# A change to a kernel

A Trainium2 kernel in raw Bass. Each change is traced through the code before it is run; then its result is given, and at the end why.

## The inputs

From the reference program:

~~~python
kernel_name = 'mk_gnn_resnorm_d1_gnn_r16_65e711'
~~~

The reference program's inputs, by name, type and shape:

~~~text
x: float32 [3125, 128]
src: int32 [100000]
dst: int32 [100000]
L0_gnn_ln1_g: float32 [2, 128]
L0_gnn_ln1_b: float32 [2, 128]
L0_gnn_Wl: float32 [2, 128, 256]
L0_gnn_bl: float32 [2, 256]
L0_gnn_Wr: float32 [2, 128, 256]
L0_gnn_br: float32 [2, 256]
L0_gnn_att: float32 [2, 2, 128]
L0_gnn_gat_b: float32 [2, 256]
L0_gnn_proj_W: float32 [2, 256, 128]
L0_gnn_proj_b: float32 [2, 128]
L0_gnn_ln2_g: float32 [2, 128]
L0_gnn_ln2_b: float32 [2, 128]
L0_gnn_W1: float32 [2, 128, 512]
L0_gnn_b1: float32 [2, 512]
L0_gnn_W2: float32 [2, 512, 128]
L0_gnn_b2: float32 [2, 128]
~~~

## The kernel

This version passes the check below. Parts that the changes do not touch are left out, as marked.

~~~python
from contextlib import ExitStack
from functools import partial
import concourse.bass as bass
from concourse import mybir
F32 = mybir.dt.float32
BF16 = mybir.dt.bfloat16
I32 = mybir.dt.int32
I16 = mybir.dt.int16
ALU = mybir.AluOpType
ACT = mybir.ActivationFunctionType
AX = mybir.AxisListType.X
P = 128
N, D, H, L, MLP, E = 3125, 128, 2, 2, 512, 100000
HD = H * D
EPS = 1e-5
SLOPE = 0.2
K = 2
UE = K * P
NU = -(-E // UE)
W = 32
HW = H * W
# ... lines 22 to 28 stand in the diff
TABW = 512
TJ = -(-E // (P * P))
EFULL = (TJ - 1) * P * P
ETILES = (E - EFULL) // P
EREST = E - EFULL - ETILES * P
NUP = TJ * P // K
RC = D + 2
XC = HD + H
MASK = 2.0 ** 100
FLOOR = -1e19
FRESH = -1e20
UT = 5
assert NT % UT == 0 and GROUPS % 2 == 1 and 2 * HALVES * RING <= TABW
def gnn(nc, x, src, dst, ln1_g, ln1_b, Wl, bl, Wr, br, att, gat_b, proj_W, proj_b, ln2_g, ln2_b, W1, b1,
        W2, b2, out):
    table = nc.dram_tensor("table", (NT * P, H * RC), F32, kind="Internal").ap()
    xr_split = nc.dram_tensor("xr_split", (3, NT * P, XC), BF16, kind="Internal").ap()
    edges_d = [nc.dram_tensor(f"edges_d{i}", (NUP, UE), I32, kind="Internal").ap() for i in range(2)]
    rel_d = nc.dram_tensor("rel_d", (TABW * UE,), I16, kind="Internal").ap()
    tabs_d = nc.dram_tensor("tabs_d", (TABW,), I32, kind="Internal").ap()
    fresh_d = nc.dram_tensor("fresh_d", (TABW,), F32, kind="Internal").ap()
    with ExitStack() as ctx:
        def sb(name, shape, dt):
            return ctx.enter_context(nc.sbuf_tensor(name, shape, dt))
        ident = sb("ident", [P, P], F32)
        ones = sb("ones", [P, P], F32)
        win_col = sb("win_col", [3 * W, 1], F32)
        src_t = sb("src_t", [P, TABW, K], I32)
        rel_s = sb("rel_s", [P, TABW // P, UE], F32)
        mask_sel = sb("mask_sel", [3 * W, HW], BF16)
        fresh = sb("fresh", [HW, TABW], F32)
        tab_b = sb("tab_b", [1, TABW], I32)
        tab_b0 = sb("tab_b0", [1, TABW], I32)
        flag_row = sb("flag_row", [1, TABW], I32)
        next_w = sb("next_w", [P, 1], F32)
        back_w = sb("back_w", [P, 1], F32)
# ... lines 65 to 71 stand in the diff
        xr3 = sb("xr3", [3 * W, NB, XC], BF16)
        psum_z = [ctx.enter_context(nc.psum_tensor(f"psum{i}", [P, 512], F32)) for i in range(8)]
        sems = []
        def end_phase():
            nc.gpsimd.dma_reset(range(sems[0].num, sems[-1].num + 1))
            nc.gpsimd.sem_clear(range(sems[0].num, sems[-1].num + 1))
            nc.all_engine_barrier()
            sems.clear()
        names = [0]
        def scratch(build, *args):
            names[0] += 1
            with ExitStack() as inner:
                def sbi(name, shape, dt):
                    return inner.enter_context(nc.sbuf_tensor(f"{name}_{names[0]}", shape, dt))
                with ExitStack() as si:
                    def semi(name):
                        sems.append(si.enter_context(nc.semaphore(f"{name}_{names[0]}")))
                        return sems[-1]
                    build(nc, sbi, semi, psum_z, *args)
                    end_phase()
        scratch(setup, dict(x=x, src=src, dst=dst, edges_d=edges_d, tabs_d=tabs_d, fresh_d=fresh_d, ident=ident,
                            ones=ones, mask_sel=mask_sel, win_col=win_col, src_t=src_t, rel_s=rel_s, fresh=fresh,
                            tab_b0=tab_b0, flag_row=flag_row, next_w=next_w, back_w=back_w, n_pass_t=n_pass_t,
                            eps_t=eps_t, xs=xs))
        n_pass = nc.values_load(n_pass_t[0:1, 0:1], min_val=1, max_val=NB)
        wlr = sb("wlr", [P, 2 * HD], F32)
        blr = sb("blr", [P, 2 * HD], F32)
        att_row = sb("att_row", [P, HD], F32)
        att08 = sb("att08", [P, HD], F32)
        gcol = sb("gcol", [P, 4], F32)
        gat_col = sb("gat_col", [P, H], F32)
        b1_col = sb("b1_col", [P, 4], F32)
        pw = sb("pw", [P, H, P], F32)
        w1 = sb("w1", [P, MLP], F32)
        w2 = sb("w2", [P, MLP // P, P], F32)
        pb_row = sb("pb_row", [P, P], F32)
        b2_row = sb("b2_row", [P, P], F32)
        wts = dict(wlr=wlr, blr=blr, att_row=att_row, gcol=gcol, gat_col=gat_col, b1_col=b1_col, pw=pw, w1=w1,
# ... lines 110 to 116 stand in the diff
        with nc.Fori(0, L) as layer:
            scratch(project_nodes, wts, st, layer)
            with nc.Fori(0, n_pass) as _:
                scratch(lay_out_steps, st)
                scratch(edge_pass, st)
            scratch(update_nodes, wts, st)
        scratch(finish, st, x, out)
def setup(nc, sb, sem, ps, g):
    lists_in = sem("lists_in")
    pads = sem("pads")
    consts = sem("consts")
    id_zero = sem("id_zero")
    rows_out = sem("rows_out")
    marks = sem("marks")
    spread = sem("spread")
    units_ready = sem("units_ready")
    steps_in = sem("steps_in")
    src_cast = sem("src_cast")
# ... lines 135 to 140 left out
    J = TABW // P
    dst_d = sb("dst_d", [P, TJ, P], I32)
    nxt_d = sb("nxt_d", [P, TJ, P], I32)
    src_d = sb("src_d", [P, TJ, P], I32)
# ... lines 145 to 147 left out
    last_i = sb("last_i", [1, NU], I32)
    last_b = sb("last_b", [1, NU], I32)
# ... lines 150 to 157 left out
    lin = sb("lin", [P, J], F32)
    stair_b = sb("stair_b", [P, 2 * J], F32)
    diff = sb("diff", [P, J], F32)
    first = sb("first", [P, J], F32)
# ... lines 162 to 165 left out
    unit_i = sb("unit_i", [P, J], I32)
    win_i = sb("win_i", [P, J], I32)
    zero_row = sb("zero_row", [1, TABW], F32)
    src_s = sb("src_s", [P, J, UE], I32)
    dst_s = sb("dst_s", [P, J, UE], I32)
    src_sf = sb("src_sf", [P, J, UE], F32)
    xs, src_t = g["xs"], g["src_t"]
    NFULL = N // P
    LISTS = 16 * 13
    with nc.Block() as block:
        @block.sync
        def _(sp):
# ... lines 178 to 191 left out
            sp.dma_start(xs[:, 0:NFULL, :], g["x"][0:NFULL * P, :].rearrange("(t p) d -> p t d", p=P)
                         ).then_inc(lists_in, 16)
            sp.dma_start(xs[0:N - NFULL * P, NFULL, :], g["x"][NFULL * P:N, :]).then_inc(lists_in, 16)
            sp.wait_ge(lists_in, LISTS)
            for r, t in enumerate((src_d, dst_d)):
                sp.dma_start(g["edges_d"][r].rearrange("u (k p) -> (u k) p", k=K).rearrange("(j c) p -> c j p", c=P),
# ... lines 198 to 205 left out
            sp.dma_start(g["fresh"][:, :], g["fresh_d"].partition_broadcast(HW)).then_inc(tabs_in, 16)
            sp.wait_ge(tabs_in, 32)
        @block.gpsimd
        def _(pool):
# ... lines 210 to 212 left out
            pool.memset(xs[:, NFULL, :], 0.0).then_inc(pads, 1)
            pool.memset(g["ident"][:, :], 0.0).then_inc(id_zero, 1)
            pool.memset(g["ones"][:, :], 1.0).then_inc(consts, 1)
            pool.memset(g["eps_t"][:, :], EPS).then_inc(consts, 1)
            pool.memset(zero_row[:, :], 0.0).then_inc(consts, 1)
            pool.wait_ge(id_zero, 1)
            pool.affine_select(out=g["ident"][:, :], in_=g["ident"][:, :], compare_op=ALU.not_equal, fill=1.0,
# ... lines 220 to 222 left out
            pool.affine_select(out=g["mask_sel"][0:W, :], in_=g["mask_sel"][0:W, :], compare_op=ALU.not_equal,
                               fill=MASK, base=0, pattern=[[0, H], [-1, W]], channel_multiplier=1
                               ).then_inc(consts, 1)
            for q in range(3):
                pool.wait_ge(consts, 5 + q)
                pool.iota(g["win_col"][W * q:W * q + W, :], [[0, 1]], base=0, channel_multiplier=1,
# ... lines 229 to 236 left out
            for r, t in enumerate((src_s, dst_s)):
                for j in range(J):
                    pool.indirect_dma_start(t[:, j, :], None, g["edges_d"][r],
                                            bass.IndirectOffsetOnAxis(ap=unit_i[:, j:j + 1], axis=0)
# ... lines 241 to 243 left out
        def _(v):
# ... lines 245 to 255 left out
            link(v.tensor_scalar(last_b[:, :], last_i[:, :], W.bit_length() - 1, None, ALU.arith_shift_right))
            link(v.tensor_copy(key[:, :], last_b[:, :]))
            link(v.tensor_tensor(key[:, :], key[:, :], unit_no[:, :], ALU.add))
            v.memset(key[0:1, NU - 1:NU], float(NU + NB - 2)).then_inc(marks, 1)
            link(v.tensor_scalar(prev_no[:, :], step_no[:, :], -1.0, None, ALU.add))
            v.wait_ge(spread, 1)
            link(v.tensor_scalar(flag[:, :], ps[1][:, 0:1], 1.0, None, ALU.min))
            link(v.tensor_scalar(keep[:, :], flag[:, :], -1.0, 1.0, ALU.mult, ALU.add))
            for j in range(2 * J):
                no = step_no if j < J else prev_no
                link(v.tensor_scalar(junk[:, j, :], ps[0][:, 0:NU], no[:, j % J:j % J + 1], 0.0, ALU.is_lt, ALU.add,
                                     accum_out=cnt[:, j:j + 1]))
            link(v.tensor_tensor(stair_b[:, 0:J], step_no[:, :], cnt[:, 0:J], ALU.subtract))
            link(v.tensor_tensor(stair_b[:, J:2 * J], prev_no[:, :], cnt[:, J:2 * J], ALU.subtract))
            link(v.tensor_scalar(stair_b[:, :], stair_b[:, :], float(NB - 1), None, ALU.min))
            link(v.tensor_scalar(lin[:, :], step_no[:, :], float(NU), flag[:, 0:1], ALU.min, ALU.mult))
            link(v.scalar_tensor_tensor(unit_f[:, :], cnt[:, 0:J], keep[:, 0:1], lin[:, :], ALU.mult, ALU.add))
            v.tensor_copy(unit_i[:, :], unit_f[:, :]).then_inc(units_ready, 1)
            link(v.tensor_scalar(win_f[:, :], stair_b[:, 0:J], keep[:, 0:1], None, ALU.mult))
            v.tensor_copy(win_i[:, :], win_f[:, :]).then_inc(tabs_ready, 1)
            link(v.tensor_tensor(diff[:, :], stair_b[:, 0:J], stair_b[:, J:2 * J], ALU.is_gt))
            link(v.tensor_scalar(first[:, :], step_no[:, :], 0.0, keep[:, 0:1], ALU.is_equal, ALU.max))
            link(v.tensor_tensor(diff[:, :], diff[:, :], first[:, :], ALU.mult))
            v.tensor_scalar(fresh_f[:, :], diff[:, :], FRESH, None, ALU.mult).then_inc(tabs_ready, 1)
            link(v.tensor_scalar(base_f[:, :], win_f[:, :], float(W), None, ALU.mult))
            link(v.tensor_scalar(g["next_w"][:, :], flag[:, :], -float(W), None, ALU.mult))
            link(v.tensor_scalar(g["back_w"][:, :], flag[:, :], float(NB * W), None, ALU.mult))
            link(v.tensor_scalar(g["flag_row"][:, :], zero_row[:, :], flag[0:1, 0:1], None, ALU.add))
            link(v.tensor_scalar(g["n_pass_t"][:, :], flag[0:1, 0:1], float(NB - 1), 1.0, ALU.mult, ALU.add))
            v.wait_ge(steps_in, 16 * 2 * J)
            v.tensor_copy(src_sf[:, :, :], src_s[:, :, :]).then_inc(src_cast, 1)
            for j in range(J):
                v.tensor_scalar(g["rel_s"][:, j, :], dst_s[:, j, :], base_f[:, j:j + 1], g["next_w"][:, 0:1],
                                ALU.subtract, ALU.subtract).then_inc(chain, 1)
            for j in range(J):
                for t in range(K):
                    c = j * K + t
                    v.wait_ge(turned, c + 1)
                    v.tensor_copy(src_t[:, P * j:P * j + P, t], ps[2 + c % 2][:, 0:P]).then_inc(copied, 1)
        @block.tensor
        def _(pe):
            pe.wait_ge(consts, 10)
            pe.wait_ge(marks, 2)
            pe.matmul(ps[0][:, 0:NU], g["ones"][0:1, :], key[:, :], start=True, stop=True)
            pe.matmul(ps[1][:, 0:1], g["ones"][:, :], uns[:, :], start=True, stop=True).then_inc(spread, 1)
            pe.wait_ge(src_cast, 2)
            for c in range(J * K):
                if c >= 2:
                    pe.wait_ge(copied, c - 1)
                pe.transpose(ps[2 + c % 2][:, 0:P], src_sf[:, c // K, c % K * P:c % K * P + P], g["ident"][:, :]
                             ).then_inc(turned, 1)
def hold(eng, semaphore, value, gate=None):
    if isinstance(value, int) and value <= 0:
        return
    eng.wait_ge(semaphore, value)
    if gate is not None:
        eng.sem_inc(gate)
def turns(eng, body):
    body(0)
    with eng.Fori(1, NT // UT) as g:
        body(g)
def row_bc(ap, n):
    return ap.unsqueeze(2).to_broadcast([ap.shape[0], ap.shape[1], n])
def center(v, link, src3, dst3, sq3, mean):
    link(v.tensor_reduce(mean[:, :], src3[:, :, :], AX, ALU.add))
    link(v.tensor_scalar(mean[:, :], mean[:, :], 1.0 / D, None, ALU.mult))
    link(v.tensor_tensor(dst3[:, :, :], src3[:, :, :], row_bc(mean[:, :], D), ALU.subtract))
def load_weights(sp, w, layer, done):
    l1 = bass.ds(layer, 1)
    loads = [
# ... lines 326 to 333 left out
        (w["pw"][:, :, :], w["proj_W"][l1].rearrange("l (h f) d -> f (l h) d", h=H)),
        (w["w2"][:, :, :], w["W2"][l1].rearrange("l (c f) d -> f (l c) d", f=P)),
        (w["gat_col"][:, :], w["gat_b"][l1].rearrange("l (h f) -> f (l h)", h=H)),
# ... lines 337 to 342 left out
def project_nodes(nc, sb, sem, ps, w, s, layer):
# ... lines 344 to 352 left out
    proj_ready = sem("proj_ready")
    proj_read = sem("proj_read")
    xr_ready = sem("xr_ready")
    hi_ready = sem("hi_ready")
    rest_ready = sem("rest_ready")
    mid_ready = sem("mid_ready")
    row_ready = sem("row_ready")
    split_ready = sem("split_ready")
    row_out = [sem(f"row_out{i}") for i in range(UT)]
    split_out = [sem(f"split_out{i}") for i in range(UT)]
    xr3_in = sem("xr3_in")
    state = sem("state")
    link_s = sem("link_s")
    var = sb("var", [P, NT], F32)
    sq = sb("sq", [P, NT, P], F32)
    xn = sb("xn", [P, UT, P], F32)
    hT = sb("hT", [P, UT, P], F32)
    row = sb("row", [P, UT, H, RC], F32)
# ... lines 371 to 377 stand in the diff
    with nc.Block() as block:
        @block.sync
        def _(sp):
            assert load_weights(sp, w, layer, weights_in) == NWTS
            @partial(turns, sp)
            def _(g):
                for k in range(UT):
                    i = g * UT + k
                    hold(sp, row_ready, i + 1, link_s)
                    sp.dma_start(s["table"][bass.ds(i * P, P), :], row[:, k, :, :].rearrange("p h c -> p (h c)")
                                 ).then_inc(row_out[k], 16)
                    hold(sp, split_ready, i + 1, link_s)
                    sp.dma_start(s["xr_split"][:, bass.ds(i * P, P), :].rearrange("q n c -> n q c"),
                                 split[:, k, :, :]).then_inc(split_out[k], 16)
            for k in range(UT):
                sp.wait_ge(row_out[k], 16 * (NT // UT))
                sp.wait_ge(split_out[k], 16 * (NT // UT))
            for q in range(3):
                sp.dma_start(s["xr3"][W * q:W * q + W, :, :],
                             s["xr_split"][q, 0:NB * W, :].rearrange("(b j) c -> j b c", j=W)).then_inc(xr3_in, 16)
# ... lines 398 to 400 left out
        def _(pool):
            pool.memset(s["acc"][:, :, :], 0.0).then_inc(state, 1)
            pool.memset(row[:, :, :, D:D + 1], 1.0).then_inc(state, 1)
            pool.tensor_copy(s["tab_b"][:, :], s["tab_b0"][:, :]).then_inc(state, 1)
        @block.vector
        def _(v):
# ... lines 407 to 411 left out
            center(v, link, xs, xc, sq, mean)
            v.tensor_copy(mean[:, 0:1], mean[:, 0:1]).then_inc(centered, 1)
            v.wait_ge(squared, 1)
            v.tensor_reduce(var[:, :], sq[:, :, :], AX, ALU.add).then_inc(var_ready, 1)
            v.wait_ge(std_ready, 1)
            link(v.reciprocal(rstd[:, :], rstd[:, :]))
            v.wait_ge(weights_in, NWTS)
            v.wait_ge(state, 3)
            link(v.tensor_scalar(s["att08"][:, :], w["att_row"][:, :], 1.0 - SLOPE, None, ALU.mult))
            base = n[0]
            @partial(turns, v)
            def _(g):
                for k in range(UT):
                    i = g * UT + k
                    v.tensor_scalar(xn[:, k, :], xc[:, bass.ds(i, 1), :].rearrange("p a d -> p (a d)"),
                                    rstd[:, bass.ds(i, 1)], None, ALU.mult).then_inc(xn_ready, 1)
                for k in range(UT):
                    i = g * UT + k
                    hold(v, proj_ready, i + 1)
                    pp = ps[bank_p[k]]
                    hold(v, row_out[k], g * 16)
                    v.tensor_tensor(row[:, k, :, 0:D], pp[:, 0:HD].rearrange("p (h d) -> p h d", h=H),
                                    w["blr"][:, 0:HD].rearrange("p (h d) -> p h d", h=H), ALU.add
                                    ).then_inc(proj_read, 1)
                    hold(v, mid_ready, g * UT)
                    v.tensor_tensor(xrf[:, k, 0:HD], pp[:, HD:2 * HD], w["blr"][:, HD:2 * HD], ALU.add
                                    ).then_inc(proj_read, 1)
                    hold(v, proj_read, 2 * i + 2)
                    for h in range(H):
                        a = w["att_row"][:, h * D:h * D + D]
                        r1 = v.tensor_tensor_reduce(sq[:, 2 * H * k + h, :], row[:, k, h, 0:D], a, SLOPE / D, 0.0, ALU.mult, ALU.add,
                                                    row[:, k, h, D + 1:D + 2])
                        r1.then_inc(row_ready, 1) if h == H - 1 else r1.then_inc(link_s, 1)
                        r2 = v.tensor_tensor_reduce(sq[:, 2 * H * k + H + h, :], xrf[:, k, h * D:h * D + D], a, SLOPE, 0.0, ALU.mult,
                                                    ALU.add, xrf[:, k, HD + h:HD + h + 1])
                        r2.then_inc(xr_ready, 1)
                for k in range(UT):
                    i = g * UT + k
                    hold(v, hi_ready, i + 1)
                    v.tensor_tensor(rest[:, k, :], xrf[:, k, :], split[:, k, 0, :], ALU.subtract
                                    ).then_inc(rest_ready, 1)
                for k in range(UT):
                    i = g * UT + k
                    hold(v, mid_ready, i + 1)
                    v.tensor_tensor(split[:, k, 2, :], rest[:, k, :], split[:, k, 1, :], ALU.subtract
                                    ).then_inc(split_ready, 1)
        @block.scalar
        def _(act):
            act.wait_ge(centered, 1)
            act.activation(sq[:, :, :], xc[:, :, :], ACT.Square).then_inc(squared, 1)
            act.wait_ge(var_ready, 1)
            act.activation(rstd[:, :], var[:, :], ACT.Sqrt, bias=s["eps_t"][:, 0:1], scale=1.0 / D
# ... lines 464 to 466 left out
            def _(g):
                for k in range(UT):
# ... lines 469 to 471 left out
                    act.activation(hT[:, k, :], ps[bank_t[k]][:, 0:P], ACT.Identity, bias=w["gcol"][:, 1:2],
                                   scale=w["gcol"][:, 0:1]).then_inc(h_ready, 1)
                for k in range(UT):
# ... lines 475 to 477 left out
                    act.copy(split[:, k, 0, :], xrf[:, k, :]).then_inc(hi_ready, 1)
                for k in range(UT):
                    i = g * UT + k
                    hold(act, rest_ready, i + 1)
                    act.copy(split[:, k, 1, :], rest[:, k, :]).then_inc(mid_ready, 1)
        @block.tensor
        def _(pe):
            pe.wait_ge(weights_in, NWTS)
            @partial(turns, pe)
            def _(g):
                for k in range(UT + 1):
                    if k < UT:
# ... lines 490 to 493 left out
                        pe.transpose(ps[bank_t[k]][:, 0:P], xn[:, k, :], s["ident"][:, :]).then_inc(xn_turned, 1)
                    if k:
# ... lines 496 to 499 left out
                        pe.matmul(ps[bank_p[j]][:, :], hT[:, j, :], w["wlr"][:, :], start=True, stop=True
                                  ).then_inc(proj_ready, 1)
def lay_out_steps(nc, sb, sem, ps, s):
# ... lines 503 to 505 left out
    with nc.Block() as block:
        @block.vector
        def _(v):
            v.tensor_scalar(s["rel_s"][:, :, :], s["rel_s"][:, :, :], s["next_w"][:, 0:1], None, ALU.add
# ... lines 510 to 517 left out
def edge_pass(nc, sb, sem, ps, s):
    rows_in = [sem(f"rows_in{i}") for i in range(RING)]
    idx_ready = sem("idx_ready")
    rel_in = [sem(f"rel_in{i}") for i in range(2)]
    one_hot_ready = sem("one_hot_ready")
    z_ready = sem("z_ready")
    prods_ready = sem("prods_ready")
    dots_done = sem("dots_done")
    score_ready = sem("score_ready")
    masked = sem("masked")
    top_ready = sem("top_ready")
    top_turned = sem("top_turned")
    unit_max = sem("unit_max")
    new_max = sem("new_max")
    drop_ready = sem("drop_ready")
    max_spread = sem("max_spread")
    shifted = sem("shifted")
    weights_ready = sem("weights_ready")
    sums_ready = sem("sums_ready")
    merged = sem("merged")
    kept = sem("kept")
    begun = sem("begun")
# ... lines 540 to 546 stand in the diff
    dots = sb("dots", [P, 2, K * H], F32)
    score = sb("score", [P, 2, K * H], F32)
    msc = sb("msc", [P, 4, K * H, W], F32)
# ... lines 550 to 591 stand in the diff
                sp.dma_start(relb[:, half, :, :].rearrange("p k e -> p (k e)"),
                             s["rel_d"][bass.ds(first, RING * UE)].partition_broadcast(3 * W)
                             ).then_inc(rel_in[half], 16)
            load(0, 0)
            load(1, RING * UE)
            with sp.Fori(1, HALVES) as h:
                for half in range(2):
                    sp.wait_ge(one_hot_ready, h * 2 * RING + (half - 1) * RING)
                    sp.sem_inc(gate)
                    load(half, (h * 2 + half) * (RING * UE))
            for half in range(2):
                sp.wait_ge(rel_in[half], 16 * HALVES)
        @block.tensor
# ... lines 605 to 642 stand in the diff
                                  stop=False)
                        pe.matmul(lin[:, t * H:t * H + H], sel, xr_b[:, HD:XC], start=False, stop=(t == K - 1))
# ... lines 645 to 666 stand in the diff
                            m = act.activation(prods[:, p, c, :], prods[:, p, c, :], ACT.Identity,
                                               bias=rows[:, kk, t, h, D + 1:D + 2], accum_out=dots[:, p, c:c + 1])
                    m.then_inc(dots_done, 1)
# ... lines 670 to 700 stand in the diff
                                           ALU.max, ALU.mult).then_inc(prods_ready, 1)
# ... lines 702 to 766 stand in the diff
    chain = sem("chain")
    att_ready = sem("att_ready")
    att_turned = sem("att_turned")
    gt_ready = sem("gt_ready")
    proj_ready = sem("proj_ready")
    x_ready = sem("x_ready")
    centered = sem("centered")
    squared = sem("squared")
    var_ready = sem("var_ready")
    std_ready = sem("std_ready")
    xn_ready = sem("xn_ready")
    xn_turned = sem("xn_turned")
    h_ready = sem("h_ready")
    up_ready = sem("up_ready")
    gelu_ready = sem("gelu_ready")
    down_ready = sem("down_ready")
    y_ready = sem("y_ready")
    link_s = sem("link_s")
    rel_back = sem("rel_back")
    q = P // W
    gT = sb("gT", [P, UT, H, P], F32)
    rden = sb("rden", [HW, NBP], F32)
    sq = sb("sq", [P, NT, P], F32)
    var = sb("var", [P, NT], F32)
    xn = sb("xn", [P, UT, P], F32)
    hT = sb("hT", [P, UT, P], F32)
# ... lines 793 to 799 stand in the diff
    def tile(ap, i):
        return ap[:, bass.ds(i, 1), :].rearrange("p a d -> p (a d)")
    with nc.Block() as block:
        @block.vector
        def _(v):
            n = [0]
            def link(ins):
                n[0] += 1
                ins.then_inc(chain, 1)
                v.wait_ge(chain, n[0])
            v.tensor_scalar(s["rel_s"][:, :, :], s["rel_s"][:, :, :], s["back_w"][:, 0:1], None, ALU.add
                            ).then_inc(rel_back, 1)
            link(v.tensor_scalar(rden[:, :], acc[:, :, D], 1e-16, None, ALU.add))
            link(v.reciprocal(rden[:, :], rden[:, :]))
            @partial(turns, v)
            def _(g):
                for k in range(UT):
                    i = g * UT + k
                    v.tensor_tensor(an[:, k, :, :], acc[:, bass.ds(i * q, q), 0:D],
                                    row_bc(rden[:, bass.ds(i * q, q)], D), ALU.mult).then_inc(att_ready, 1)
                for k in range(UT):
                    i = g * UT + k
                    hold(v, proj_ready, i + 1)
                    v.tensor_tensor(tmp[:, k, :], ps[bank2[k]][:, 0:P], w["pb_row"][:, :], ALU.add
                                    ).then_inc(y_ready, 1)
                    hold(v, y_ready, i + 1)
                    v.tensor_tensor(tile(xs, i), tile(xs, i), tmp[:, k, :], ALU.add).then_inc(x_ready, 1)
            v.wait_ge(x_ready, NT)
            center(v, link, xs, xc, sq, mean)
            v.tensor_copy(mean[:, 0:1], mean[:, 0:1]).then_inc(centered, 1)
            v.wait_ge(squared, 1)
            v.tensor_reduce(var[:, :], sq[:, :, :], AX, ALU.add).then_inc(var_ready, 1)
            v.wait_ge(std_ready, 1)
            link(v.reciprocal(rstd[:, :], rstd[:, :]))
            @partial(turns, v)
            def _(g):
                for k in range(UT):
                    i = g * UT + k
                    v.tensor_scalar(xn[:, k, :], tile(xc, i), rstd[:, bass.ds(i, 1)], None, ALU.mult
                                    ).then_inc(xn_ready, 1)
                for k in range(UT):
                    i = g * UT + k
                    hold(v, down_ready, i + 1)
                    v.tensor_tensor(tmp[:, k, :], ps[bank3[k]][:, 0:P], w["b2_row"][:, :], ALU.add
                                    ).then_inc(y_ready, 1)
                    hold(v, y_ready, NT + i + 1)
                    v.tensor_tensor(tile(xs, i), tile(xs, i), tmp[:, k, :], ALU.add).then_inc(x_ready, 1)
        @block.scalar
        def _(act):
            @partial(turns, act)
            def _(g):
                for k in range(UT):
# ... lines 852 to 855 left out
                    t4 = ps[bank[k]][:, 0:q * HW].rearrange("p (q h w) -> p q h w", q=q, h=H)
                    for h in range(H):
# ... lines 858 to 860 left out
            act.activation(sq[:, :, :], xc[:, :, :], ACT.Square).then_inc(squared, 1)
            act.wait_ge(var_ready, 1)
            act.activation(rstd[:, :], var[:, :], ACT.Sqrt, bias=s["eps_t"][:, 0:1], scale=1.0 / D
                           ).then_inc(std_ready, 1)
            @partial(turns, act)
            def _(g):
                for k in range(UT):
                    i = g * UT + k
                    hold(act, xn_turned, i + 1)
                    act.activation(hT[:, k, :], ps[bank[k]][:, 0:P], ACT.Identity, bias=w["gcol"][:, 3:4],
                                   scale=w["gcol"][:, 2:3]).then_inc(h_ready, 1)
                for k in range(UT):
# ... lines 873 to 876 left out
                    for c in range(MLP // P):
                        m = act.activation(ge[:, k, c, :], ps[bank2[k]][:, c * P:c * P + P], ACT.Gelu_apprx_tanh,
# ... lines 879 to 881 left out
        def _(pe):
            @partial(turns, pe)
            def _(g):
                for k in range(UT):
# ... lines 886 to 888 left out
                    for j in range(q):
                        m = pe.transpose(ps[bank[k]][:, j * HW:j * HW + HW], an[:, k, j, :],
                                         s["ident"][0:HW, 0:HW])
                    m.then_inc(att_turned, 1)
                for k in range(UT):
# ... lines 894 to 896 left out
                    for h in range(H):
                        m = pe.matmul(ps[bank2[k]][:, 0:P], gT[:, k, h, :], w["pw"][:, h, :], start=(h == 0),
                                      stop=(h == H - 1))
                    m.then_inc(proj_ready, 1)
            pe.wait_ge(x_ready, NT)
            @partial(turns, pe)
            def _(g):
                for k in range(UT):
# ... lines 905 to 907 left out
                    pe.transpose(ps[bank[k]][:, 0:P], xn[:, k, :], s["ident"][:, :]).then_inc(xn_turned, 1)
                for k in range(UT + 1):
                    if k < UT:
# ... lines 911 to 913 left out
                        for c in range(MLP // P):
                            m = pe.matmul(ps[bank2[k]][:, c * P:c * P + P], w["w1"][:, c * P:c * P + P],
                                          hT[:, k, :], start=True, stop=True)
                        m.then_inc(up_ready, 1)
                    if k:
                        j = k - 1
                        i = g * UT + j
                        hold(pe, gelu_ready, i + 1)
                        hold(pe, y_ready, NT + g * UT + max(j - 1, 0))
                        for c in range(MLP // P):
                            m = pe.matmul(ps[bank3[j]][:, 0:P], ge[:, j, c, :], w["w2"][:, c, :], start=(c == 0),
                                          stop=(c == MLP // P - 1))
                        m.then_inc(down_ready, 1)
def finish(nc, sb, sem, ps, s, x, out):
    chain = sem("chain")
    x_in = sem("x_in")
    centered = sem("centered")
    squared = sem("squared")
    var_ready = sem("var_ready")
    std_ready = sem("std_ready")
    y_ready = sem("y_ready")
    stored = sem("stored")
# ... lines 936 to 942 stand in the diff
        def _(sp):
            sp.dma_start(x0[:, 0:F, :], x[0:F * P, :].rearrange("(t p) d -> p t d", p=P)).then_inc(x_in, 16)
            sp.dma_start(x0[0:N - F * P, F, :], x[F * P:N, :]).then_inc(x_in, 16)
            sp.wait_ge(y_ready, 1)
            sp.dma_start(out[0:F * P, :].rearrange("(t p) d -> p t d", p=P), sq[:, 0:F, :]).then_inc(stored, 16)
            sp.dma_start(out[F * P:N, :], sq[0:N - F * P, F, :]).then_inc(stored, 16)
            sp.wait_ge(stored, 32)
        @block.vector
        def _(v):
            n = [0]
            def link(ins):
                n[0] += 1
                ins.then_inc(chain, 1)
                v.wait_ge(chain, n[0])
            v.wait_ge(x_in, 32)
            link(v.tensor_tensor(xs[:, 0:F, :], xs[:, 0:F, :], x0[:, 0:F, :], ALU.add))
            link(v.tensor_tensor(xs[0:N - F * P, F, :], xs[0:N - F * P, F, :], x0[0:N - F * P, F, :], ALU.add))
            center(v, link, xs, xc, sq, mean)
            v.tensor_copy(mean[:, 0:1], mean[:, 0:1]).then_inc(centered, 1)
            v.wait_ge(squared, 1)
            v.tensor_reduce(var[:, :], sq[:, :, :], AX, ALU.add).then_inc(var_ready, 1)
            v.wait_ge(std_ready, 1)
            link(v.reciprocal(rstd[:, :], rstd[:, :]))
            v.tensor_tensor(sq[:, :, :], xc[:, :, :], row_bc(rstd[:, :], D), ALU.mult).then_inc(y_ready, 1)
        @block.scalar
        def _(act):
            act.wait_ge(centered, 1)
            act.activation(sq[:, :, :], xc[:, :, :], ACT.Square).then_inc(squared, 1)
            act.wait_ge(var_ready, 1)
            act.activation(rstd[:, :], var[:, :], ACT.Sqrt, bias=s["eps_t"][:, 0:1], scale=1.0 / D
# ... lines 973 to 976 left out
_OUTS = [((N, D), 'float32')]
# ... lines 978 to 995 left out
~~~

## The check

Each version is built for the chip and then run in the instruction-level simulator with its race detector on. The run must end, and the outputs must be finite and agree with the reference within bounds. A version can fail by a data race, a semaphore race, a deadlock, NaN or inf, wrong values, a read of memory that it has not written, or a refusal by the build. The simulator fills memory that was never written with NaN and refuses most reads of bytes that still belong to an earlier tile.

## Change 1, to the kernel above

~~~diff
--- before.py
+++ after.py
@@ -22,7 +22,7 @@
 NB = -(-N // W)
 NT = -(-N // P)
 NBP = NT * P // W
-RING = 8
+RING = 12
 GROUPS = -(-(NU + NB - 1) // RING)
 NS = GROUPS * RING
 HALVES = GROUPS // 2 + 1
@@ -65,7 +65,6 @@
         n_pass_t = sb("n_pass_t", [1, 1], I32)
         eps_t = sb("eps_t", [P, 1], F32)
         xs = sb("xs", [P, NT, P], F32)
-        xc = sb("xc", [P, NT, P], F32)
         mean = sb("mean", [P, NT], F32)
         rstd = sb("rstd", [P, NT], F32)
         acc = sb("acc", [HW, NBP, D + 1], F32)
@@ -110,7 +109,7 @@
                    w2=w2, pb_row=pb_row, b2_row=b2_row, Wl=Wl, Wr=Wr, bl=bl, br=br, att=att, gat_b=gat_b,
                    proj_W=proj_W, proj_b=proj_b, ln1_g=ln1_g, ln1_b=ln1_b, ln2_g=ln2_g, ln2_b=ln2_b, W1=W1, b1=b1,
                    W2=W2, b2=b2)
-        st = dict(ident=ident, ones=ones, xs=xs, xc=xc, mean=mean, rstd=rstd, eps_t=eps_t, table=table,
+        st = dict(ident=ident, ones=ones, xs=xs, mean=mean, rstd=rstd, eps_t=eps_t, table=table,
                   xr_split=xr_split, xr3=xr3, acc=acc, mask_sel=mask_sel, win_col=win_col, src_t=src_t,
                   rel_s=rel_s, rel_d=rel_d, fresh=fresh, att08=att08, tab_b=tab_b,
                   tab_b0=tab_b0, flag_row=flag_row, next_w=next_w, back_w=back_w)
@@ -371,7 +370,8 @@
     xrf = sb("xrf", [P, UT, XC], F32)
     rest = sb("rest", [P, UT, XC], F32)
     split = sb("split", [P, UT, 3, XC], BF16)
-    xs, xc, mean, rstd = s["xs"], s["xc"], s["mean"], s["rstd"]
+    xc = sb("xc", [P, NT, P], F32)
+    xs, mean, rstd = s["xs"], s["mean"], s["rstd"]
     NWTS = 16 * 16
     bank_t = [0, 1, 2, 0, 1]
     bank_p = [3, 4, 5, 3, 4]
@@ -540,7 +540,7 @@
     gate = sem("gate")
     tab_next = sem("tab_next")
     rows = sb("rows", [P, RING, K, H, RC], F32)
-    idx = sb("idx", [P, RING, K], I32)
+    idx = sb("idx", [P, 2, RING, K], I32)
     relb = sb("relb", [3 * W, 2, RING, UE], I16)
     oh = sb("oh", [3 * W, 2, UE], BF16)
     prods = sb("prods", [P, 2, K * H, D], F32)
@@ -550,42 +550,58 @@
     top = sb("top", [P, 2, HW], F32)
     umax = sb("umax", [HW, 1], F32)
     nmax = sb("nmax", [HW, 2, 1], F32)
-    drop = sb("drop", [HW, 2, 1], F32)
+    drop = sb("drop", [HW, 4, 1], F32)
     dmax = sb("dmax", [P, 2, K * HW], F32)
     wgt = sb("wgt", [P, 2, K, HW], F32)
     decay = sb("decay", [HW, 4, 1], F32)
     carry = sb("carry", [HW, 2, D + 1], F32)
-    BZ, BR, BT, BM, BS = (0, 1), (2, 3), 4, 7, (5, 6)
+    BZ, BR, BT, BS = (0, 1), (2, 3, 4), 5, (6, 7)
+    TM = P
     MS = 8
     acc = s["acc"]
     def exists(i, lag):
         return not isinstance(i, int) or 0 <= i - lag < NS
     def groups(eng, tick, lo, tail):
         for k in range(RING):
-            tick(k, lambda c, k=k: k + c)
+            tick(k, lambda c, k=k: k + c, 0)
         with eng.Fori(1, GROUPS) as g:
             r = {c: eng.snap(g * RING + c) for c in range(lo, RING + 2)}
             for k in range(RING):
-                tick(k, lambda c, k=k: r[k + c])
+                tick(k, lambda c, k=k: r[k + c], g)
         for k in range(tail):
-            tick(k, lambda c, k=k: NS + k + c)
+            tick(k, lambda c, k=k: NS + k + c, GROUPS)
+    def pairs(eng, tick, lo, tail):
+        for k in range(RING):
+            tick(k, lambda c, k=k: k + c, 0, 0)
+        with eng.Fori(1, HALVES) as h:
+            for half in (1, 0):
+                r = {c: eng.snap(h * (2 * RING) - half * RING + c) for c in range(lo, RING + 2)}
+                for k in range(RING):
+                    tick(k, lambda c, k=k: r[k + c], half, h)
+        for k in range(tail):
+            tick(k, lambda c, k=k: NS + k + c, 0, HALVES)
     with nc.Block() as block:
         @block.gpsimd
         def _(pool):
-            def tick(k, at):
+            def take(half, first):
+                pool.tensor_copy(idx[:, half, :, :], s["src_t"][:, bass.ds(first, RING), :]).then_inc(idx_ready, 1)
+            def tick(k, at, half, turn):
                 i = at(0)
                 hold(pool, sums_ready, at(1 - RING), gate)
-                pool.tensor_copy(idx[:, k, :], s["src_t"][:, bass.ds(i, 1), :].rearrange("p a k -> p (a k)")
-                                 ).then_inc(idx_ready, 1)
-                hold(pool, idx_ready, at(1), gate)
+                if k == 0:
+                    hold(pool, idx_ready, turn * 2 - half + 1, gate)
                 for t in range(K):
                     pool.indirect_dma_start(rows[:, k, t, :, :].rearrange("p h c -> p (h c)"), None,
                                             s["table"][:, :],
-                                            bass.IndirectOffsetOnAxis(ap=idx[:, k, t:t + 1], axis=0)
+                                            bass.IndirectOffsetOnAxis(ap=idx[:, half, k, t:t + 1], axis=0)
                                             ).then_inc(rows_in[k], 16)
-            groups(pool, tick, 1 - RING, 0)
+                if k == RING - 1:
+                    take(1 - half, at(1))
+            take(0, 0)
+            pairs(pool, tick, 1 - RING, 0)
             for k in range(RING):
                 pool.wait_ge(rows_in[k], 16 * K * GROUPS)
+            pool.wait_ge(idx_ready, GROUPS + 1)
         @block.sync
         def _(sp):
             def load(half, first):
@@ -605,38 +621,25 @@
         def _(pe):
             def tick(k, at, turn):
                 i = at(0)
-                if exists(i, 3):
-                    hold(pe, top_ready, at(-2), gate)
-                    hold(pe, unit_max, at(-3), gate)
-                    pe.transpose(ps[BT][0:HW, 0:P], top[:, (k - 3) % 2, :], s["ident"][:, :]).then_inc(top_turned, 1)
                 if exists(i, 0):
                     b = pe.value_load(s["tab_b"][0:1, bass.ds(i, 1)], min_val=0, max_val=NB - 1)
-                    z, lin = ps[BZ[k % 2]], ps[BR[k % 2]]
-                    hold(pe, prods_ready, at(-1), gate)
+                    hold(pe, one_hot_ready, at(1), gate)
+                else:
+                    hold(pe, top_ready if exists(i, 3) else new_max, at(-2) if exists(i, 3) else at(-3), gate)
+                if exists(i, 3):
+                    pe.transpose(ps[BT][0:HW, 0:P], top[:, (k - 3) % 2, :], s["ident"][:, :]
+                                 ).then_inc(top_turned, 1)
+                if exists(i, 4):
+                    pe.transpose(ps[BT][:, TM:TM + HW], nmax[:, k % 2, :].to_broadcast([HW, P]),
+                                 s["ident"][0:HW, 0:HW]).then_inc(max_spread, 1)
+                if exists(i, 0):
+                    z, lin = ps[BZ[k % 2]], ps[BR[k % 3]]
                     pe.wait_ge(rows_in[k], turn * (16 * K) + 16 * K)
                     pe.sem_inc(gate)
                     for t in range(K):
                         pe.matmul(z[:, t * HD:t * HD + HD], s["ident"][:, :], rows[:, k, t, :, 0:D],
                                   start=(t == 0), stop=False)
-                if exists(i, 5):
-                    hold(pe, weights_ready, at(-4))
-                    hold(pe, merged, at(-6))
-                    kk = (k - 5) % RING
-                    out = ps[BS[kk % 2]]
-                    for t in range(K):
-                        for h in range(H):
-                            m = pe.matmul(out[h * W:h * W + W, 0:D + 1], wgt[:, kk % 2, t, h * W:h * W + W],
-                                          rows[:, kk, t, h, 0:D + 1], start=(t == 0), stop=(t == K - 1))
-                    m.then_inc(sums_ready, 1)
-                if exists(i, 3):
-                    hold(pe, new_max, at(-2), gate)
-                    hold(pe, shifted, at(-3), gate)
-                    pe.transpose(ps[BM][:, 0:HW], nmax[:, (k - 3) % 2, :].to_broadcast([HW, P]),
-                                 s["ident"][0:HW, 0:HW]).then_inc(max_spread, 1)
-                if exists(i, 0):
                     xr_b = s["xr3"][:, bass.ds(b, 1), :].rearrange("p a c -> p (a c)")
-                    hold(pe, masked, at(-1), gate)
-                    hold(pe, one_hot_ready, at(1), gate)
                     for t in range(K):
                         sel = oh[:, k % 2, t * P:t * P + P]
                         pe.matmul(lin[:, MS + t * HW:MS + t * HW + HW], sel, s["mask_sel"][:, :], start=(t == 0),
@@ -645,22 +648,31 @@
                         m = pe.matmul(z[:, t * HD:t * HD + HD], sel, xr_b[:, 0:HD], start=False,
                                       stop=(t == K - 1))
                     m.then_inc(z_ready, 1)
-            for k in range(RING):
-                tick(k, lambda c, k=k: k + c, 0)
-            with pe.Fori(1, GROUPS) as g:
-                r = {c: pe.snap(g * RING + c) for c in range(-6, RING + 1)}
-                for k in range(RING):
-                    tick(k, lambda c, k=k: r[k + c], g)
-            for k in range(5):
-                tick(k, lambda c, k=k: NS + k + c, 0)
+                if exists(i, 5):
+                    hold(pe, weights_ready, at(-4))
+                    if not exists(i, 0):
+                        hold(pe, merged, at(-6))
+                    kk = (k - 5) % RING
+                    out = ps[BS[kk % 2]]
+                    for t in range(K):
+                        for h in range(H):
+                            m = pe.matmul(out[h * W:h * W + W, 0:D + 1], wgt[:, kk % 2, t, h * W:h * W + W],
+                                          rows[:, kk, t, h, 0:D + 1], start=(t == 0), stop=(t == K - 1))
+                    m.then_inc(sums_ready, 1)
+            groups(pe, tick, -6, 5)
         @block.scalar
         def _(act):
-            def tick(k, at):
+            def tick(k, at, turn):
                 i = at(0)
+                if exists(i, 7):
+                    b = act.value_load(s["tab_b"][0:1, bass.ds(at(-7), 1)], min_val=0, max_val=NB - 1)
+                    hold(act, merged, at(-6))
+                    hold(act, kept, at(-7))
+                    act.copy(acc[:, bass.ds(b, 1), :].rearrange("p a c -> p (a c)"), carry[:, (k - 7) % 2, :]
+                             ).then_inc(kept, 1)
                 if exists(i, 1):
                     p, kk = (k - 1) % 2, (k - 1) % RING
                     hold(act, prods_ready, at(0))
-                    hold(act, score_ready, at(-2))
                     for t in range(K):
                         for h in range(H):
                             c = t * H + h
@@ -670,31 +682,22 @@
                 if exists(i, 4):
                     p = k % 2
                     hold(act, shifted, at(-3))
-                    hold(act, sums_ready, at(-5))
-                    act.activation(decay[:, k % 4, :], drop[:, p, :], ACT.Exp)
+                    act.activation(decay[:, k % 4, :], drop[:, k % 4, :], ACT.Exp)
                     act.activation(wgt[:, p, :, :].rearrange("p t c -> p (t c)"), dmax[:, p, :], ACT.Exp
                                    ).then_inc(weights_ready, 1)
-                if exists(i, 7):
-                    b = act.value_load(s["tab_b"][0:1, bass.ds(at(-7), 1)], min_val=0, max_val=NB - 1)
-                    hold(act, merged, at(-6))
-                    hold(act, kept, at(-7))
-                    act.copy(acc[:, bass.ds(b, 1), :].rearrange("p a c -> p (a c)"), carry[:, (k - 7) % 2, :]
-                             ).then_inc(kept, 1)
             groups(act, tick, -7, 7)
         @block.vector
         def _(v):
             def one_hot(k, at, c, half):
                 kk = (k + c) % RING
-                hold(v, z_ready, at(c - 1))
                 v.tensor_scalar(oh[:, kk % 2, :], relb[:, half if k + c < RING else 1 - half, kk, :],
                                 s["win_col"][:, 0:1], None, ALU.is_equal).then_inc(one_hot_ready, 1)
-            def tick(k, at, half, next_in):
+            def tick(k, at, half, turn):
                 i = at(0)
                 p = k % 2
                 if exists(i, 1):
                     q = (k - 1) % 2
                     hold(v, z_ready, at(0))
-                    hold(v, dots_done, at(-2))
                     v.scalar_tensor_tensor(prods[:, q, :, :].rearrange("p (t h) d -> p t (h d)", t=K),
                                            ps[BZ[q]][:, :].rearrange("p (t c) -> p t c", t=K), 0.0,
                                            s["att08"][:, :].unsqueeze(1).to_broadcast([P, K, HD]),
@@ -702,65 +705,56 @@
                 if exists(i, 3):
                     hold(v, top_turned, at(-2))
                     v.tensor_reduce(umax[:, :], ps[BT][0:HW, 0:P], AX, ALU.max).then_inc(unit_max, 1)
+                if exists(i, 2):
+                    hold(v, dots_done, at(-1))
+                    v.tensor_tensor(score[:, p, :], dots[:, p, :], ps[BR[(k - 2) % 3]][:, 0:K * H], ALU.add
+                                    ).then_inc(score_ready, 1)
                 if exists(i, 4):
                     hold(v, max_spread, at(-3))
-                    hold(v, weights_ready, at(-5))
+                    if not exists(i, 2):
+                        hold(v, weights_ready, at(-5))
                     v.tensor_tensor(dmax[:, p, :].rearrange("p (t c) -> p t c", t=K),
                                     msc[:, k % 4, :, :].rearrange("p (t h) w -> p t (h w)", t=K),
-                                    ps[BM][:, 0:HW].unsqueeze(1).to_broadcast([P, K, HW]), ALU.subtract
+                                    ps[BT][:, TM:TM + HW].unsqueeze(1).to_broadcast([P, K, HW]), ALU.subtract
                                     ).then_inc(shifted, 1)
-                if exists(i, 2):
-                    hold(v, dots_done, at(-1))
-                    v.tensor_tensor(score[:, p, :], dots[:, p, :], ps[BR[p]][:, 0:K * H], ALU.add
-                                    ).then_inc(score_ready, 1)
                 if exists(i, 3):
                     q = (k - 3) % 2
                     fresh = s["fresh"][:, bass.ds(at(-3), 1)]
                     hold(v, unit_max, at(-2))
-                    hold(v, max_spread, at(-4))
                     v.scalar_tensor_tensor(nmax[:, q, :], nmax[:, 1 - q, :], fresh, umax[:, :], ALU.add, ALU.max
                                            ).then_inc(new_max, 1)
                 if exists(i, 2):
                     hold(v, score_ready, at(-1))
                     v.scalar_tensor_tensor(msc[:, (k - 2) % 4, :, :],
-                                           ps[BR[p]][:, MS:MS + K * HW].rearrange("p (c w) -> p c w", w=W), -MASK,
-                                           score[:, p, :].unsqueeze(2).to_broadcast([P, K * H, W]),
+                                           ps[BR[(k - 2) % 3]][:, MS:MS + K * HW].rearrange("p (c w) -> p c w", w=W),
+                                           -MASK, score[:, p, :].unsqueeze(2).to_broadcast([P, K * H, W]),
                                            ALU.add, ALU.add).then_inc(masked, 1)
                 if exists(i, 3):
                     hold(v, new_max, at(-2))
-                    hold(v, weights_ready, at(-4))
-                    v.scalar_tensor_tensor(drop[:, q, :], nmax[:, 1 - q, :], fresh, nmax[:, q, :], ALU.add,
-                                           ALU.subtract).then_inc(drop_ready, 1)
+                    v.scalar_tensor_tensor(drop[:, (k - 3) % 4, :], nmax[:, 1 - q, :], fresh, nmax[:, q, :],
+                                           ALU.add, ALU.subtract).then_inc(drop_ready, 1)
+                if exists(i, 6):
+                    hold(v, sums_ready, at(-5))
+                    hold(v, merged, at(-6))
+                    if not exists(i, 2):
+                        hold(v, kept, at(-7))
+                    v.scalar_tensor_tensor(carry[:, p, :], carry[:, 1 - p, :], decay[:, (k - 6) % 4, :],
+                                           ps[BS[p]][0:HW, 0:D + 1], ALU.mult, ALU.add).then_inc(merged, 1)
                 if exists(i, 2):
                     hold(v, masked, at(-1))
-                    hold(v, top_turned, at(-3))
                     m4 = msc[:, (k - 2) % 4, :, :].rearrange("p (t h) w -> p t (h w)", t=K)
                     v.scalar_tensor_tensor(top[:, p, :], m4[:, 0, :], FLOOR, m4[:, 1, :], ALU.max, ALU.max
                                            ).then_inc(top_ready, 1)
                 if k == RING - 1 and exists(i, -1):
-                    v.wait_ge(rel_in[1 - half], next_in)
+                    v.wait_ge(rel_in[1 - half], turn * 16 + 16)
                 if exists(i, -1):
                     one_hot(k, at, 1, half)
-                if exists(i, 6):
-                    hold(v, sums_ready, at(-5))
-                    hold(v, merged, at(-6))
-                    hold(v, kept, at(-7))
-                    v.scalar_tensor_tensor(carry[:, p, :], carry[:, 1 - p, :], decay[:, (k - 6) % 4, :],
-                                           ps[BS[p]][0:HW, 0:D + 1], ALU.mult, ALU.add).then_inc(merged, 1)
             v.memset(nmax[:, 1, :], 0.0).then_inc(begun, 1)
             v.memset(carry[:, 1, :], 0.0).then_inc(begun, 1)
             v.wait_ge(begun, 2)
             v.wait_ge(rel_in[0], 16)
             one_hot(0, lambda c: c, 0, 0)
-            for k in range(RING):
-                tick(k, lambda c, k=k: k + c, 0, 16)
-            with v.Fori(1, (GROUPS + 1) // 2) as h:
-                for q in range(2):
-                    r = {c: v.snap(h * (2 * RING) + (q - 1) * RING + c) for c in range(-7, RING + 2)}
-                    for k in range(RING):
-                        tick(k, lambda c, k=k: r[k + c], 1 - q, h * 16 + 16)
-            for k in range(6):
-                tick(k, lambda c, k=k: NS + k + c, 0, 0)
+            pairs(v, tick, -7, 6)
             v.wait_ge(kept, NS)
             v.tensor_tensor(s["tab_b"][:, :], s["tab_b"][:, :], s["flag_row"][:, :], ALU.add).then_inc(tab_next, 1)
 def update_nodes(nc, sb, sem, ps, w, s):
@@ -793,7 +787,8 @@
     ge = sb("ge", [P, UT, MLP // P, P], F32)
     an = ge[0:HW, :, 0:q, :]
     tmp = sb("tmp", [P, UT, P], F32)
-    xs, xc, mean, rstd, acc = s["xs"], s["xc"], s["mean"], s["rstd"], s["acc"]
+    xc = sb("xc", [P, NT, P], F32)
+    xs, mean, rstd, acc = s["xs"], s["mean"], s["rstd"], s["acc"]
     bank = [0, 1, 2, 0, 1]
     bank2 = [3, 4, 5, 3, 4]
     bank3 = [6, 7, 6, 7, 6]
@@ -936,7 +931,8 @@
     x0 = sb("x0", [P, NT, P], F32)
     sq = sb("sq", [P, NT, P], F32)
     var = sb("var", [P, NT], F32)
-    xs, xc, mean, rstd = s["xs"], s["xc"], s["mean"], s["rstd"]
+    xc = sb("xc", [P, NT, P], F32)
+    xs, mean, rstd = s["xs"], s["mean"], s["rstd"]
     F = N // P
     with nc.Block() as block:
         @block.sync
~~~

### Trace

1. The hunks, in order.
 - RING 8 → 12 changes GROUPS, NS and HALVES.
 - `xc` leaves the persistent set and becomes local in `project_nodes`, `update_nodes` and `finish`.
 - `idx` gains a half dimension, and `drop` goes from 2 to 4 slots.
 - PSUM: `BR` takes banks 2, 3, 4. `BT` is bank 5 and also holds the max spread at `TM=P`. `BS` is 6, 7, and `BM` is gone.
 - `groups`/`pairs` pass a turn. Pool copies `idx` per group.
 - The tensor queue is reordered behind one `one_hot_ready` wait.
 - Scalar moves the `acc` copy first and drops two waits.
 - Vector reorders its work, drops many waits, and uses `BR[(k-2)%3]`.

2. Constants. NB=98, NT=25, NU=391. 488 steps / 12 gives GROUPS=41 (odd), NS=492, HALVES=21, and 2\*21\*12=504 ≤ 512. `pairs` runs h=1..20 with starts 24h-12 and 24h, so the last start is 480. All 41 groups are covered once. 12 divides by 2, 3 and 4, so every modular slot continues across groups.

3. Are the four new steps 488..491 harmful? `key` ends at 487, so their count is 391 and their window is clamped to 97 with no fresh mark. Unit 391 starts at edge 100096, past E. The pad-filling lines are left out, but unit 390 also contains pads in window 97. An unmatched row gets -MASK, its weight is exp of a huge negative, and decay is 1. On the printed lines the repeated `acc` copy is harmless.

4. Space in `edge_pass`, per partition: `rows` 16640→24960, `relb` 8192→12288, `idx` 64→192, `drop` +8, `xc` -12800. The net is a decrease. The other phases hold the same `xc` locally, and `center` writes it before `Square` reads it in all three.

5. Pool. Does `take(1 - half, at(1))` overwrite indices still being read? At k=11 of group g, i=12g+11, and the tick waited `sums_ready` ≥ 12g. Every unit of group g-1 is summed, hence its gathers landed. The counts are 1 for group 0, 2h for h/half 1, and 2h+1 for h/half 0. The final total is 42 = GROUPS+1. The last take covers columns 492..503 of 512.

6. Sync and `rel_in`. One-hots before reload are 12 and 24 at h=1. Vector's last wait is 20\*16+16=336, equal to 21 loads. It matches.

7. Vector tick i, by unit: prods i-1, umax i-3, score i-2, dmax i-4, nmax i-3, msc i-2, drop i-3, carry i-6, top i-2, one-hot i+1. Tensor tick i waits `one_hot_ready` ≥ i+1, which is the end of vector tick i-1. At i=20 that is 21, after top 17, nmax 16, BZ read 18, BR reads 17 and carry 13. So BR[20%3], last unit 17, is free; BZ[0], unit 18, is free; and BS for unit 15, last unit 13, is free. Tail ticks 492..494 use `top_ready` ≥ i-2 and 495, 496 use `new_max` ≥ i-3, with `merged` for BS. These close.

8. Removed waits, at i=20.
 - `prods` over unit 17: the previous tick's score waited `dots_done` ≥ 18.
 - `dots` over 17: `prods_ready` ≥ 20 follows vector tick 19.
 - `wgt` over 14: `shifted` ≥ 17 follows `max_spread` ≥ 17, issued on tensor after tick 19's sums of unit 14. The Trainium skill's TensorE page has matmuls complete in program order.
 - `dmax` over 14: `dots_done` ≥ 19 comes from scalar tick 19, after scalar tick 18's weights. The tail keeps `weights_ready`.
 - `top` over 16: `top_turned` ≥ 18.
 - `nmax` over 15: `max_spread` ≥ 17.
 - `drop[1]` over 13: `dots_done` ≥ 19 is past scalar tick 17.
 - `carry` over 12: that copy is now first in scalar tick 19, before those dots. The tail waits `kept`.
 Each has an ordering path.

9. Can it hang? Tensor i needs vector i-1, and its sums need scalar i-1. Vector i needs tensor i's two transposes, z of tick i-1, and dots of scalar i-1. Scalar i needs `merged` from vector i-1, then prods and `shifted` from vector i. No edge returns to the same or a later tick, so there is no cycle.

10. The shared bank. In tensor tick i the two writes are adjacent: `pe.transpose(ps[BT][0:HW, 0:P], top...).then_inc(top_turned, 1)` and then `pe.transpose(ps[BT][:, TM:TM + HW], nmax...).then_inc(max_spread, 1)`. Column ranges 0:128 and 128:192 fp32 both lie in bank 5, bytes 0..511 and 512..767. Is the vector read ordered after the second? Vector's umax does `hold(v, top_turned, at(-2))` and then reads `ps[BT][0:HW, 0:P]`. At i=4 this waits for 2, which the first transpose of tick 4 supplies. Its earlier wait, `z_ready` ≥ 4, comes from tensor tick 3. The wait for the spread, `hold(v, max_spread, at(-3))`, stands two vector operations later, before dmax.

11. Does anything hold the second transpose until umax is done? No wait stands between the transposes. The gate at the head, `one_hot_ready` ≥ 5, covers vector tick 3 only, and the old `unit_max` wait is gone. Tensor may therefore write bank 5, partitions 0..127, while vector reads bank 5, partitions 0..63. They share quadrants 0 and 1. The byte ranges differ, so values in the model need not change, but the Trainium skill's PSUM page says a TensorE write against a VectorE read in one bank × quadrant collides even at disjoint columns, and that the hardware does not arbitrate. The old code had the spread in bank 7, apart from bank 4. The pair recurs on every tick from 4 through NS+2.

12. Other same-bank pairs. The dmax read of bank 5 follows `max_spread`, and tensor's next write there waits for the end of that vector tick. BR, BZ and BS use another bank or the gate of step 7. Register demand rises (25 snaps per half on pool), and no printed line gives a limit.

13. Weighing: space, counts, tails and byte-level hazards close. What remains is the unordered access of bank 5, first at i=4, early in the first edge pass. The forecast is a PSUM bank conflict between the spread transpose and the umax reduce. The doubt is whether the detector judges by bank or only by bytes.

Verdict before the run: it fails with a data race (chance of passing: 30 in 100).

### Result

The version failed with a data race.

~~~text
PsumBankConflict: PSUM bank conflict (core 0): DVE READ(psum5) and the earlier PE WRITE(psum5) both use PSUM bank 5, partitions 0-31, and nothing orders them: the earlier instruction is PE instruction #95 and engine DVE is only synchronized with PE instructions through #94.
Prior Instruction I-1567 :  PE Matmult out=[dt.float32@psum5_set+128:[[512, 128], [1, 64]]] in=[dt.float32@ident_set:[[128, 64], [1, 64]], dt.float32@nmax_4_set:[[2, 64], [0, 128]]] start_tensor_calc=True stop_tensor_calc=True is_transpose=True tile_size=(64, 128) tile_position=(0, 0)  update:S[max_spread_4]++1
Current Instruction I-3246 : DVE TensorReduce wait:S[top_turned_4]>=2 out=[dt.float32@umax_4_set:[[1, 64], [1, 1]]] in=[dt.float32@psum5_set:[[512, 64], [1, 128]]] op=AluOpType.max axis=AxisListType.X  update:S[unit_max_4]++1
~~~

## Trying a fix

Steps 10 and 11 found it: PE #95 is tick 4's spread into psum5, while top_turned>=2 orders DVE's umax only through #94. Separately, tail tick 496 waits for new_max>=493, but only 492 units increment it; step 7 missed that.

~~~diff
--- before.py
+++ after.py
@@ -625,5 +625,5 @@
                     b = pe.value_load(s["tab_b"][0:1, bass.ds(i, 1)], min_val=0, max_val=NB - 1)
                     hold(pe, one_hot_ready, at(1), gate)
-                else:
+                elif exists(i, 4):
                     hold(pe, top_ready if exists(i, 3) else new_max, at(-2) if exists(i, 3) else at(-3), gate)
                 if exists(i, 3):
@@ -705,4 +705,6 @@
                 if exists(i, 3):
                     hold(v, top_turned, at(-2))
+                    if exists(i, 4):
+                        hold(v, max_spread, at(-3))
                     v.tensor_reduce(umax[:, :], ps[BT][0:HW, 0:P], AX, ALU.max).then_inc(unit_max, 1)
                 if exists(i, 2):
~~~

With `max_spread` counted before umax, both bank 5 writes precede both vector reads, and the next tick's head wait protects those reads. The spread needs only the previous tick's nmax, so no cycle arises. Tick 496 writes no bank 5 data; its sums keep `weights_ready` and `merged`, both reachable. Counts through the tail and slot reuse close on recount. Register demand and left-out lines remain the doubt. Chance of passing: 85 in 100.

The patched version passed the check.

The pass confirms that both hunks together suffice for the check; neither was tested alone, and the patched version was not run on a chip. It is a cure: umax gives up only its overlap with the spread transpose. For the bank conflict, issuing the spread before the top transpose should also do, since `top_turned` would then cover both; this was not run, and the wait of tick 496 would still need the first hunk. "The spread needs only the previous tick's nmax" holds for data; the transpose also stands behind the `one_hot_ready` or tail gate, which needs nothing later than the previous vector tick.

## Why change 1 failed

The rule, in the message and the Trainium skill's PSUM page, is that two engines may not be unordered in one bank and quadrant, even at disjoint columns. Before the change the spread had a bank of its own, `BM = 7`, and the top transpose in bank 4 waited for `unit_max`.

A chip would be harmed if the accesses overlap: the page says the hardware does not arbitrate, raises `PSUM_COLLISION`, and colliding reads mostly return wrong data.

The second fault, which no run showed, has its own rule: a wait for at least a count hangs if the count exceeds all the increments that will ever come.

The trace in hindsight. Steps 10 and 11 decided it: tick 4, the adjacent transposes, and a wait that only the first one feeds.

Step 7 is false at "495, 496 use `new_max` ≥ i-3" followed by "These close": the wait of tick 496 can never be met, because `new_max` gets one increment per step of NS=492.

Step 13 is false at "counts, tails and byte-level hazards close", for the same reason. Step 9 found no cycle but never compared this wait with its final total. The patched version lacks this wait.

The message settles the doubt whether the detector judges by bank or only by bytes: by bank and partitions. The pass settles the register doubt for the build. Step 3 rested partly on left-out pad lines.

To carry over. When two PSUM results are merged into one bank, check that every access there by another engine is ordered against every write into that bank and quadrant, not only the one whose data it reads: either the access waits for the write, or the write waits for the access. When a tail wait switches semaphore, compare its last value with that semaphore's final total.
